# A change to a kernel

A Trainium2 kernel in raw Bass. Each change is traced through the code before it is run; then its result is given, and at the end why.

## The inputs

The reference program's inputs, by name, type and shape:

~~~text
L0_attn_x: float32 [8, 256, 256]
L0_attn_w_qkv: float32 [256, 768]
L0_attn_w_out: float32 [256, 256]
L0_attn_ln_scale: float32 [16]
L0_attn_ln_bias: float32 [16]
L0_ffn_gate_w: float32 [64, 256]
L0_ffn_experts_w1: float32 [64, 176, 256]
L0_ffn_experts_w2: float32 [64, 256, 176]
L0_ffn_shared_gate_up: float32 [704, 256]
L0_ffn_shared_down: float32 [256, 352]
L0_c: float32 [8, 256]
L0_wmod: float32 [256, 1536]
~~~

## The kernel

This version passes the check below. Parts that the changes do not touch are left out, as marked.

~~~python
from contextlib import ExitStack
import concourse.bass as bass
from concourse import mybir
ALU = mybir.AluOpType
ACT = mybir.ActivationFunctionType
F32 = mybir.dt.float32
F32R = mybir.dt.float32r
F16 = mybir.dt.float16
I32 = mybir.dt.int32
U32 = mybir.dt.uint32
AX_X = mybir.AxisListType.X
P = 128
B, N, E = 8, 256, 256
TOK = B * N
TILES = TOK // P
EC = E // P
HEADS, D = 16, 16
QK = 2 * E // P
GROUP = 512
TURNS = TOK // GROUP
S_RING, A_RING = 4, 3
UNITS = 16
TPG = GROUP // P
BPG = GROUP // N
NEXP, INNER, TOPK = 64, 176, 6
IC = 2
IP = INNER // IC
ROUTED_TILES = (TOK * TOPK + NEXP * (P - 1)) // P
RING = 4
SLOT_TILES = -(-ROUTED_TILES // RING) * RING
SHARED = 352
SH_CHUNKS = [(0, 128), (128, 128), (256, 96)]
EPS = 1e-5
CST = {}
# ... lines 35 to 39 left out
NCST = _at
HST = {}
_at = 0
for _name, _n in (("before", P), ("ones", P), ("exp_before", NEXP), ("exp_upto", NEXP),
                  ("tiles", SLOT_TILES), ("slots", P)):
    HST[_name] = (_at, _at + _n)
    _at += _n
NHST = _at
def build(nc, x, w_qkv, w_out, ln_cols, gate_t, w1_t, w2_t, gu_t, down_t, c_t, wmod, cst, hst, sel_d, out):
    with ExitStack() as ctx:
        def sb(name, shape, dt=F32):
            return ctx.enter_context(nc.sbuf_tensor(name, shape, dt))
        def sem(name):
            return ctx.enter_context(nc.semaphore(name))
        h2_dram = nc.dram_tensor("h2_rows", [TOK, E], F32, kind="Internal").ap()
        y_dram = nc.dram_tensor("expert_rows", [SLOT_TILES * P, E], F32, kind="Internal").ap()
        PS = ctx.enter_context(nc.psum_tensor("PS", [P, 8, 512], F32))
        cs = sb("cs", [P, NCST])
        hs = sb("hs", [P, NHST], F16)
        ln_col = sb("ln_col", [P, 2])
        wqkv_sb = sb("wqkv_sb", [P, EC, 3 * E])
        wout_sb = sb("wout_sb", [P, EC, E])
        gate_sb = sb("gate_sb", [P, EC, NEXP])
        mod_col = sb("mod_col", [P, 2, EC, B])
        mod_row = sb("mod_row", [P, B * 4 * E])
        x_all = sb("x_all", [P, TILES * E])
        h2T_all = sb("h2T_all", [P, EC, TOK])
        lg = sb("lg", [P, TILES * NEXP])
        mx = sb("mx", [P, TILES])
        zs = sb("zs", [P, TILES])
        p8 = sb("p8", [P, TILES, 8])
# ... lines 71 to 86 left out
        early_stack = ExitStack()
        def early(name, shape, dt=F32):
            return early_stack.enter_context(nc.sbuf_tensor(name, shape, dt))
        modulation_stack = ExitStack()
        def modulation(name, shape, dt=F32):
            return modulation_stack.enter_context(nc.sbuf_tensor(name, shape, dt))
        wmod_sb = modulation("wmod_sb", [P, EC, 6 * E])
        rows = modulation("rows", [B, 4, E])
        sel_sb = modulation("sel_sb", [B, B * P])
        cT = modulation("cT", [P, EC, B])
        silu_c = modulation("silu_c", [P, EC, B])
        rneg = modulation("rneg", [B, 2, E])
        rsgn = modulation("rsgn", [B, 2, E])
        modulation_stack.close()
        mod_now = early("mod_now", [P, 2, EC, BPG])
        st = early("st", [P, TPG, 6])
        mv = early("mv", [P, TPG, 2])
        sd = early("sd", [P, TPG])
        rstd = early("rstd", [P, TPG])
        xn = early("xn", [P, TPG, E])
        hT = early("hT", [P, EC, GROUP])
# ... lines 108 to 115 left out
        q_lo = early("q_lo", [P, 2, 2, GROUP], F32R)
        k_hi = early("k_hi", [P, 2, GROUP], F32R)
        k_lo = early("k_lo", [P, 2, GROUP], F32R)
        kk = early("kk", [P, 2, GROUP])
        v_sb = early("v_sb", [P, TPG, HEADS, D])
        va = early("va", [P, TPG, HEADS, 2, D + 1], F32R)
        s2 = early("s2", [P, S_RING, 2, 384])
        a_hi = early("a_hi", [P, A_RING, 2, 384], F32R)
        a_lo = early("a_lo", [P, A_RING, 2, 384], F32R)
        rows_av = early("rows_av", [2 * (D + 1), 2, 2, N])
        av = early("av", [P, 2 * 4, D + 1])
        rden = early("rden", [P, 2 * 4])
        o_sb = early("o_sb", [P, TPG, E])
        oT = early("oT", [P, 2, EC, P])
        gated = early("gated", [P, BPG, 2 * E])
        h2 = early("h2", [P, TPG, E])
        h2T = s2[:, 0:2, :, :].rearrange("p s r n -> p (s r n)")[:, 0:EC * GROUP].rearrange("p (c n) -> p c n", c=EC)
        early_stack.close()
        def late(name, shape, dt=F32):
            return ctx.enter_context(nc.sbuf_tensor(name, shape, dt))
        ex = late("ex", [P, TILES, NEXP])
        pr = late("pr", [P, TILES, NEXP + 2])
        rep = late("rep", [P, TILES, NEXP + 2])
        comb = late("comb", [P, TILES, NEXP])
        pos1 = late("pos1", [P, TILES, NEXP])
        mask = late("mask", [P, TILES, NEXP], F16)
        cum = late("cum", [P, TILES, NEXP], F16)
# ... lines 143 to 151 left out
        xgT = late("xgT", [P, 2, EC, P])
        w1b = late("w1b", [P, RING, EC, INNER])
        w2b = late("w2b", [IP, RING, IC, E])
        hx = late("hx", [IP, 2, IC, P])
        yb = late("yb", [P, RING, E])
        ki = late("ki", [P, 2, TOPK], U32)
        yg = late("yg", [P, 2, TOPK, E])
        acc = late("acc", [P, 2, E])
        def C(name, rows_=P):
            a, b = CST[name]
            return cs[0:rows_, a:b]
        def H(name, rows_=P):
            a, b = HST[name]
            return hs[0:rows_, a:b]
        ident = C("ident")
        s_wm = sem("modulation_weights_loaded")
# ... lines 168 to 170 left out
        s_x = sem("x_loaded")
        s_set = sem("buffers_set")
        s_silu = sem("silu_c_ready")
        s_modp = sem("mod_product")
        s_modc = sem("mod_columns")
        s_rowp = sem("rows_product")
        s_rows = sem("rows_ready")
        s_bc = sem("rows_broadcast")
        s_bce = sem("broadcast_copied")
        s_chain = sem("vector_steps")
        s_achain = sem("scalar_steps")
        s_turn = sem("vector_turn_steps")
        s_mv = sem("moments")
        s_sd = sem("deviation")
        s_xn = sem("normed")
# ... lines 186 to 221 left out
        s_h2d = sem("h2_stored")
        s_h2t = sem("h2_turned")
        s_h2T = sem("h2_turned_copied")
        s_h2k = sem("h2_turned_kept")
        s_lgp = sem("logits_product")
        s_lg = sem("logits_ready")
        s_ls = sem("logits_less_max")
# ... lines 229 to 262 left out
        s_wait = sem("waited")
        def then(eng, semaphore, value):
            eng.wait_ge(semaphore, value)
            eng.sem_inc(s_wait, 1)
        def project_out(pe, t, j):
            pe.wait_ge(s_oT, 4 * j + t + 1)
            for c in range(EC):
                last = nc.tensor.matmul(PS[:, 2 + t // 2, (t % 2) * E:(t % 2 + 1) * E], oT[:, t % 2, c, :],
                                        wout_sb[:, c, :], start=(c == 0), stop=(c == EC - 1))
            last.then_inc(s_ao, 1)
        def heads_norm(dve, j, idx, next_):
            v = nc.vector
            bb, f, par, _ = unit(2 * idx)
            dve.wait_ge(s_back, UNITS * j + 2 * idx + 2)
            if idx >= 1:
                dve.wait_ge(s_on, 8 * j + idx)
            o = PS[:, 6 + idx % 2, 0:2 * 4 * 2 * (D + 1)].rearrange("p (m a d) -> p m d a", a=2, d=D + 1)
            v.tensor_reduce(av[:, :, :], o, AX_X, ALU.add).then_inc(s_av4, 1)
            dve.wait_ge(s_av4, 8 * j + idx + 1)
            next_(v.reciprocal(rden[:, :], av[:, :, D]))
            dst = o_sb[:, 2 * bb:2 * bb + 2, f * P:(f + 1) * P].rearrange("p t (g a d) -> p t g a d", a=2, d=D)
            v.tensor_tensor(dst[:, :, :, par, :], av[:, :, 0:D].rearrange("p (t g) d -> p t g d", t=2),
                            rden[:, :].rearrange("p (t g) -> p t g", t=2).unsqueeze(3).broadcast_to([P, 2, 4, D]),
                            ALU.mult).then_inc(s_on, 1)
        def unit(n):
            return n // 8, n // 4 % 2, n // 2 % 2, n % 2
        N_W = 5
        block = ctx.enter_context(nc.Block())
        @block.sync
        def _(sp):
            sp.dma_start(cT[:, :, :], c_t.rearrange("(c p) b -> p c b", p=P)).then_inc(s_wm, 16)
            sp.dma_start(wmod_sb[:, :, :], wmod.rearrange("(c p) n -> p c n", p=P)).then_inc(s_wm, 16)
            sp.dma_start(sel_sb[:, :], sel_d).then_inc(s_wm, 16)
            sp.dma_start(cs[:, :], cst).then_inc(s_cst, 16)
            sp.dma_start(x_all[:, :].rearrange("p (t f) -> p t f", f=E),
                         x.rearrange("(t p) f -> p t f", p=P)).then_inc(s_x, 16)
            sp.dma_start(wqkv_sb[:, :, :], w_qkv.rearrange("(c p) n -> p c n", p=P)).then_inc(s_w, 16)
            sp.dma_start(ln_col[:, :], ln_cols).then_inc(s_w, 16)
            sp.dma_start(wout_sb[:, :, :], w_out.rearrange("(c p) n -> p c n", p=P)).then_inc(s_w, 16)
            sp.dma_start(gate_sb[:, :, :], gate_t.rearrange("(c p) n -> p c n", p=P)).then_inc(s_w, 16)
            sp.dma_start(hs[:, :], hst).then_inc(s_w, 16)
            with sp.Fori(0, TURNS) as j:
                then(sp, s_h2, 2 * j + 2)
                sp.dma_start(h2_dram[bass.ds(j * GROUP, GROUP), :].rearrange("(t p) f -> p t f", p=P),
                             h2[:, :, :]).then_inc(s_h2d, 16)
            sp.wait_ge(s_eo, 1)
            sp.wait_ge(s_h2d, 16 * TURNS + 16)
            sp.wait_ge(s_h2k, TURNS)
            sp.dma_start(gu_sb[:, :, :], gu_t.rearrange("(c p) n -> p c n", p=P)).then_inc(s_ws, 16)
            sp.dma_start(down_sb[:, 0:2, :], down_t[0:2 * P].rearrange("(c p) n -> p c n", p=P)).then_inc(s_ws, 16)
            sp.dma_start(down_sb[0:SHARED - 2 * P, 2, :], down_t[2 * P:SHARED]).then_inc(s_ws, 16)
            def load(tile, rnd, slot):
                e = sp.value_load(e_of[0:1, bass.ds(tile, 1)] if rnd is not None else e_of[0:1, tile:tile + 1],
                                  min_val=0, max_val=NEXP - 1)
                if rnd is not None:
                    then(sp, s_m1, tile - RING + 1)
                sp.dma_start(w1b[:, slot, :, :], w1_t[bass.ds(e, 1)].rearrange("a (c p) i -> p (a c) i", p=P))\
                    .then_inc(s_w1[slot], 16)
                if rnd is not None:
                    then(sp, s_m2, tile - RING + 1)
                sp.dma_start(w2b[:, slot, :, :], w2_t[bass.ds(e, 1)].rearrange("a (c p) h -> p (a c) h", p=IP))\
                    .then_inc(s_w2[slot], 16)
            for slot in range(RING):
                load(slot, None, slot)
            with sp.Fori(1, SLOT_TILES // RING) as r:
                for slot in range(RING):
                    load(r * RING + slot, r, slot)
            with sp.Fori(0, TILES // 2) as r:
                for b in range(2):
                    then(sp, s_final, 2 * r + b + 1)
                    sp.dma_start(out[bass.ds((2 * r + b) * P, P), :], acc[:, b, :]).then_inc(s_out[b], 16)
            for b in range(2):
                sp.wait_ge(s_out[b], 16 * (TILES // 2))
        @block.tensor
        def _(pe):
            mm = nc.tensor.matmul
            pe.wait_ge(s_silu, 1)
            pe.wait_ge(s_wm, 16 * 3)
            for kind in range(2):
                for c in range(EC):
                    at = (kind * EC + c) * B
                    for k in range(EC):
                        last = mm(PS[:, 0, at:at + B], wmod_sb[:, k, kind * E + c * P:kind * E + (c + 1) * P],
                                  silu_c[:, k, :], start=(k == 0), stop=(k == EC - 1))
            last.then_inc(s_modp, 1)
            for half in range(2):
                for k in range(EC):
                    last = mm(PS[0:B, 1 + half, :], silu_c[:, k, :],
                              wmod_sb[:, k, (2 + 2 * half) * E:(4 + 2 * half) * E], start=(k == 0), stop=(k == EC - 1))
            last.then_inc(s_rowp, 1)
            pe.wait_ge(s_rows, 1)
            pe.wait_ge(s_modc, 1)
            for b in range(B):
                for half in range(2):
                    n = 2 * b + half
                    if n >= 4:
                        pe.wait_ge(s_bce, n - 3)
                    mm(PS[:, 4 + n % 4, :], sel_sb[:, b * P:(b + 1) * P],
                       rows[:, 2 * half:2 * half + 2, :].rearrange("b k f -> b (k f)"),
                       start=True, stop=True).then_inc(s_bc, 1)
            pe.wait_ge(s_bce, 2 * B)
            pe.wait_ge(s_cst, 16)
            pe.wait_ge(s_w, 16 * N_W)
            with pe.Fori(0, TURNS) as j:
                for t in range(TPG):
                    pe.wait_ge(s_xn, TPG * j + t + 1)
                    for c in range(EC):
                        last = nc.tensor.transpose(PS[:, t // 2, c * N + t % 2 * P:c * N + (t % 2 + 1) * P], xn[:, t, c * P:(c + 1) * P], ident)
# ... lines 371 to 378 left out
                def values(t):
                    for k in range(EC):
                        last = mm(PS[:, t // 2, (t % 2) * E:(t % 2 + 1) * E], hT[:, k, t * P:(t + 1) * P],
                                  wqkv_sb[:, k, 2 * E:3 * E], start=(k == 0), stop=(k == EC - 1))
                    last.then_inc(s_v, 1)
                def centre(u):
                    pe.wait_ge(s_rope, 4 * j + u + 1)
                    if u >= 2:
                        pe.wait_ge(s_fin, 4 * j + u - 1)
                    mm(PS[:, 4 + u % 2, :], C("centre"), rc[:, u % 2, :], start=True, stop=False)
                    mm(PS[:, 4 + u % 2, :], C("centre_swap"), rs[:, u % 2, :], start=False, stop=True)\
                        .then_inc(s_cent, 1)
                def variance(u):
                    pe.wait_ge(s_sq, 4 * j + u + 1)
                    if u >= 2:
                        pe.wait_ge(s_qsd, 4 * j + u - 1)
                    mm(PS[:, 6 + u % 2, :], C("var"), sq[:, u % 2, :], start=True, stop=True).then_inc(s_var, 1)
                pe.wait_ge(s_hT, 4 * j + 4)
                proj(0)
                proj(1)
# ... lines 399 to 437 left out
                        def all_queries(a):
                            return bass.AP(a.tensor, a.offset, [list(a.ap[0]), [2 * P, 2], [1, P]])
# ... lines 440 to 507 left out
            def collect(n, b, first=False, final=False):
                pe.wait_ge(s_hot, n + 1)
                for k in range(TOPK):
                    last = mm(PS[:, 3, 0:SLOT_TILES], hot_s[:, b, k, :], hot_g[:, b, k, :],
                              start=(first and k == 0), stop=(final and k == TOPK - 1))
                last.then_inc(s_hotm, 1)
# ... lines 514 to 548 left out
            LOOPS = SLOT_TILES // RING - 1
            def step(g, q, r, **kw):
                turn(g + 1, q + (r + 1) // RING, (r + 1) % RING)
                inner(g, q + r // RING, r % RING)
                outer(g - 1, q + (r - 1) // RING, (r - 1) % RING, **kw)
# ... lines 554 to 562 left out
            pe.wait_ge(s_ws, 16 * 3)
            pe.wait_ge(s_h2k, TURNS)
            pe.wait_ge(s_yb, SLOT_TILES)
            def shared(j, first=False):
# ... lines 567 to 584 left out
            shared(0, first=True)
            with pe.Fori(1, TURNS) as j:
                shared(j)
        @block.scalar
        def _(act):
            a = nc.scalar.activation
            act.wait_ge(s_wm, 16 * 3)
            a(silu_c[:, :, :], cT[:, :, :], ACT.Silu).then_inc(s_silu, 1)
            for n in range(2 * B):
                act.wait_ge(s_bc, n + 1)
                a(mod_row[:, n * 2 * E:(n + 1) * 2 * E], PS[:, 4 + n % 4, :], ACT.Copy).then_inc(s_bce, 1)
            act.wait_ge(s_cst, 16)
            act.wait_ge(s_w, 16 * N_W)
            eps = C("eps")
            with act.Fori(0, TURNS) as j:
                act.wait_ge(s_mv, j + 1)
                a(sd[:, :], mv[:, :, 1], ACT.Sqrt, bias=eps).then_inc(s_sd, 1)
                act.wait_ge(s_now, j + 1)
                for bb in range(BPG):
                    act.wait_ge(s_xnT, 4 * j + 2 * bb + 2)
                    for c in range(EC):
                        a(hT[:, c, bb * N:(bb + 1) * N], PS[:, bb, c * N:(c + 1) * N], ACT.Identity,
                          bias=mod_now[:, 0, c, bb:bb + 1], scale=mod_now[:, 1, c, bb:bb + 1]).then_inc(s_hT, 1)
                def squares(u):
                    act.wait_ge(s_cent, 4 * j + u + 1)
                    if u >= 2:
                        act.wait_ge(s_var, 4 * j + u - 1)
                    a(sq[:, u % 2, :], PS[:, 4 + u % 2, :], ACT.Square).then_inc(s_sq, 1)
                def deviation(u):
                    act.wait_ge(s_var, 4 * j + u + 1)
                    if u >= 2:
                        act.wait_ge(s_fin, 4 * j + u - 1)
                    a(qsd[:, u % 2, :], PS[:, 6 + u % 2, :], ACT.Sqrt, bias=eps).then_inc(s_qsd, 1)
                def q_scale(u):
                    if u >= 1:
                        act.wait_ge(s_fin, 4 * j + u)
                    a(scaled[:, :], PS[:, 4 + u % 2, :], ACT.Identity, scale=ln_col[:, 0:1]).then_inc(s_scale, 1)
                def q_high(u):
                    act.wait_ge(s_fin, 4 * j + u + 1)
                    for par in range(2):
                        a(q_hi[:, par, u, :], q_sum[:, :], ACT.Identity, scale=C(("even", "odd")[par])).then_inc(s_qh, 1)
                def k_high(f):
                    act.wait_ge(s_kk, 2 * j + f + 1)
                    a(k_hi[:, f, :], kk[:, f, :], ACT.Identity).then_inc(s_kh, 1)
# ... lines 629 to 650 left out
                def high(n):
                    act.wait_ge(s_s4, UNITS * j + n + 1)
                    if n >= A_RING:
                        act.wait_ge(s_av, UNITS * j + n - A_RING + 1)
                    a(a_hi[:, n % A_RING, :, :], s2[:, n % S_RING, :, :], ACT.Identity).then_inc(s_hi, 1)
                def square(n):
                    act.wait_ge(s_sc, UNITS * j + n + 1)
                    if n >= S_RING:
                        act.wait_ge(s_lo, UNITS * j + n - S_RING + 1)
                    a(s2[:, n % S_RING, :, :], PS[:, 2 * (n % 2):2 * (n % 2) + 2, 0:384], ACT.Square).then_inc(s_s2, 1)
# ... lines 661 to 693 left out
            def store(tile, slot):
                act.wait_ge(s_yb, tile + 1)
                act.dma_start(y_dram[bass.ds(tile * P, P), :], yb[:, slot, :]).then_inc(s_yd[slot], 16)
            silu(0, 0, first=True)
            silu(1, 1, first=True)
# ... lines 699 to 722 left out
        def _(dve):
            v = nc.vector
            steps = [0]
            def link(ins):
                steps[0] += 1
                ins.then_inc(s_chain, 1)
                dve.wait_ge(s_chain, steps[0])
            dve.sem_inc(s_h2d, 16)
            dve.wait_ge(s_modp, 1)
            both = PS[:, 0, 0:2 * EC * B]
            v.tensor_copy(mod_col[:, 0, :, :].rearrange("p c b -> p (c b)"), both[:, 0:EC * B])
            v.tensor_scalar(mod_col[:, 1, :, :].rearrange("p c b -> p (c b)"), both[:, EC * B:2 * EC * B], 1.0, None,
                            ALU.add).then_inc(s_modc, 1)
            dve.wait_ge(s_rowp, 1)
            v.tensor_copy(rows[:, 0:2, :].rearrange("b k f -> b (k f)"), PS[0:B, 1, :])
            v.tensor_scalar(rows[:, 2, :], PS[0:B, 2, 0:E], 1.0, None, ALU.add)
            link(v.tensor_copy(rows[:, 3, :], PS[0:B, 2, E:2 * E]))
            gates = rows[:, 0:4:3, :]
            v.tensor_scalar(rneg[:, :, :], gates, -1.0, None, ALU.mult)
            link(v.tensor_scalar(rsgn[:, :, :], gates, 0.0, 2.0, ALU.is_ge, ALU.mult))
            link(v.tensor_tensor(rneg[:, :, :], gates, rneg[:, :, :], ALU.max))
            link(v.tensor_scalar(rneg[:, :, :], rneg[:, :, :], 0.25, None, ALU.max))
            link(v.tensor_scalar(rsgn[:, :, :], rsgn[:, :, :], -1.0, None, ALU.add))
            v.tensor_tensor(gates, rsgn[:, :, :], rneg[:, :, :], ALU.mult).then_inc(s_rows, 1)
            dve.wait_ge(s_x, 16)
            dve.wait_ge(s_cst, 16)
            dve.wait_ge(s_w, 16 * N_W)
            dve.wait_ge(s_modc, 1)
            dve.wait_ge(s_bce, 2 * B)
            v.memset(va[:, :, :, 0, D:D + 1].bitcast(F32).rearrange("p t h d -> p (t h) d"), 1.0)
            v.memset(va[:, :, :, 1, D:D + 1].bitcast(F32).rearrange("p t h d -> p (t h) d"), 0.0).then_inc(s_set, 1)
            PER = 24
            with dve.Fori(0, TURNS) as j:
                done = [0]
                def next_(ins):
                    done[0] += 1
                    ins.then_inc(s_turn, 1)
                    dve.wait_ge(s_turn, j * PER + done[0])
                def moments(ts):
                    for t in ts:
                        ins = v.bn_stats(st[:, t, :], x_all[:, bass.ds((TPG * j + t) * E, E)])
                    done[0] += 1
                    ins.then_inc(s_turn, 1)
                    then(dve, s_turn, j * PER + done[0])
                    for t in ts:
                        ins = v.bn_aggr(mv[:, t, :], st[:, t, :])
                    return ins
                moments(range(TPG)).then_inc(s_mv, 1)
                v.tensor_copy(mod_now[:, :, :, :].rearrange("p k c b -> p (k c) b"),
                              mod_col[:, :, :, :].rearrange("p k c b -> p (k c) b")[:, :, bass.ds(BPG * j, BPG)])\
# ... lines 773 to 775 left out
                for t in range(TPG):
                    v.tensor_scalar(xn[:, t, :], x_all[:, bass.ds((TPG * j + t) * E, E)], mv[:, t, 0:1],
                                    rstd[:, t:t + 1], ALU.subtract, ALU.mult).then_inc(s_xn, 1)
                cos = C("cos").unsqueeze(1).broadcast_to([P, BPG, N])
                sin = C("sin").unsqueeze(1).broadcast_to([P, BPG, N])
                def two(ap):
                    return ap.rearrange("p (b n) -> p b n", b=BPG)
                def rope(u):
# ... lines 784 to 786 left out
                    v.tensor_tensor(two(rc[:, u % 2, :]), two(PS[:, 2 + u % 2, :]), cos, ALU.mult)
                    v.tensor_tensor(two(rs[:, u % 2, :]), two(PS[:, 2 + u % 2, :]), sin, ALU.mult).then_inc(s_rope, 1)
                def q_shift(u):
                    dve.wait_ge(s_scale, 2 * j + u + 1)
# ... lines 791 to 793 left out
                    v.scalar_tensor_tensor(out=q_sum[:, :], in0=qsd[:, u % 2, :], scalar=ln_col[:, 1:2],
                                           in1=scaled[:, :], op0=ALU.mult, op1=ALU.add).then_inc(s_fin, 1)
                def q_low(u):
                    dve.wait_ge(s_qh, 4 * j + 2 * u + 2)
# ... lines 798 to 801 left out
                def k_norm(u):
                    dve.wait_ge(s_qsd, 4 * j + u + 1)
                    dve.wait_ge(s_fin, 4 * j + u)
                    next_(v.reciprocal(qrs[:, :], qsd[:, u % 2, :]))
                    v.tensor_tensor(kk[:, u - 2, :], PS[:, 4 + u % 2, :], qrs[:, :], ALU.mult).then_inc(s_fin, 1)
                rope(0)
                rope(1)
# ... lines 809 to 822 left out
                for n in range(UNITS):
                    dve.wait_ge(s_msk, UNITS * j + n + 1)
                    m = s2[:, n % S_RING, :, :].rearrange("p r n -> p (r n)")
                    v.tensor_tensor(m, m, m, ALU.mult).then_inc(s_s4, 1)
                    if n >= 1:
                        low(n - 1)
                    if n % 2 == 0 and n >= 6:
                        heads_norm(dve, j, n // 2 - 3, next_)
                low(UNITS - 1)
                for idx in range(UNITS // 2 - 3, UNITS // 2):
                    heads_norm(dve, j, idx, next_)
                for bb in range(BPG):
                    mrow = (BPG * j + bb) * 4 * E
                    def row(kind):
                        return mod_row[:, bass.ds(mrow + kind * E, E)].unsqueeze(1).broadcast_to([P, 2, E])
                    def tiles(ap):
                        return ap.rearrange("p (t f) -> p t f", t=2)
                    xs = tiles(x_all[:, bass.ds((TPG * j + 2 * bb) * E, 2 * E)])
                    dve.wait_ge(s_ao, 4 * j + 2 * bb + 2)
                    next_(v.tensor_tensor(tiles(gated[:, bb, :]), tiles(PS[:, 2 + bb, :]), row(0), ALU.mult))
                    v.tensor_tensor(xs, tiles(gated[:, bb, :]), xs, ALU.add).then_inc(s_turn, 1)
                    done[0] += 1
                    then(dve, s_turn, j * PER + done[0])
                    moments((2 * bb, 2 * bb + 1)).then_inc(s_mv2, 1)
                    dve.wait_ge(s_sd2, 2 * j + bb + 1)
                    next_(v.reciprocal(rstd[:, 2 * bb:2 * bb + 2], sd[:, 2 * bb:2 * bb + 2]))
                    if bb == 0:
# ... lines 850 to 853 left out
                    hh = h2[:, 2 * bb:2 * bb + 2, :]
                    ins.then_inc(s_turn, 1)
                    done[0] += 1
                    dve.wait_ge(s_turn, j * PER + done[0])
                    next_(v.tensor_tensor(hh, hh, row(2), ALU.mult))
                    v.tensor_tensor(hh, hh, row(1), ALU.add).then_inc(s_h2, 1)
                assert done[0] == PER, done[0]
            dve.wait_ge(s_lg, TURNS)
            v.memset(pr[:, :, NEXP:NEXP + 1], 8.0)
            v.memset(pr[:, :, NEXP + 1:NEXP + 2], 9.0)
            v.memset(cum[:, 0, :], 0.0)
            wide = [P, TILES, NEXP]
            lg3 = lg[:, :].rearrange("p (t e) -> p t e", t=TILES)
            link(v.tensor_reduce(mx[:, :], lg3, AX_X, ALU.max))
            v.tensor_tensor(ex[:, :, :], lg3, mx[:, :].unsqueeze(2).broadcast_to(wide), ALU.subtract).then_inc(s_ls, 1)
            dve.wait_ge(s_ex, 1)
            link(v.tensor_reduce(zs[:, :], ex[:, :, :], AX_X, ALU.add))
# ... lines 871 to 880 left out
            link(ins)
            v.tensor_scalar(mask[:, :, :], rep[:, :, 0:NEXP], -1.0, None, ALU.is_equal).then_inc(s_mask, 1)
            dve.wait_ge(s_mask, 1)
            for i in range(1, TILES):
                ins = v.tensor_tensor(cum[:, i, :], cum[:, i - 1, :], mask[:, i - 1, :], ALU.add)
                if i < TILES - 1:
                    link(ins)
            ins.then_inc(s_mask, 1)
            dve.wait_ge(s_n, 1)
            link(v.tensor_copy(n_col[:, :], PS[0:NEXP, 0, 0:1]))
# ... lines 891 to 896 left out
            link(v.tensor_copy(e_end[:, :], PS[0:NEXP, 3, 0:1]))
            v.tensor_scalar(e_cmp[:, :], H("tiles", NEXP), e_end[:, 0:1], None, ALU.is_ge).then_inc(s_ec, 1)
            dve.wait_ge(s_e, 1)
            link(v.tensor_scalar(e_row[:, :], PS[0:1, 4, 0:SLOT_TILES], float(NEXP - 1), None, ALU.min))
# ... lines 901 to 934 left out
            def copy_x(tile, slot, first=False):
                b = slot % 2
                dve.wait_ge(s_xt, tile + 1)
                if not first:
                    dve.wait_ge(s_m1, tile - 1)
                v.tensor_copy(xgT[:, b, :, :].rearrange("p c n -> p (c n)"), PS[:, b, 0:E]).then_inc(s_xT, 1)
            def copy_y(tile, rnd, slot, first=False):
                b = slot % 2
                dve.wait_ge(s_m2, tile + 1)
                if not first:
                    dve.wait_ge(s_yd[slot], 16 * rnd)
                v.tensor_copy(yb[:, slot, :], PS[:, 6 + b, 0:E]).then_inc(s_yb, 1)
            copy_x(0, 0, first=True)
# ... lines 948 to 963 left out
            link(v.tensor_tensor(comb[:, :, :], comb[:, :, :], mx[:, :].unsqueeze(2).broadcast_to(wide), ALU.mult))
            for k in range(TOPK):
                link(v.tensor_tensor(ex[:, :, :], pos1[:, :, :],
                                     slot8[:, :, k:k + 1].broadcast_to(wide), ALU.is_equal))
                link(v.tensor_tensor(ex[:, :, :], ex[:, :, :], comb[:, :, :], ALU.mult))
                link(v.tensor_reduce(wk[:, k, :], ex[:, :, :], AX_X, ALU.add))
            def combine(i, j, t, chain, first=False):
                b = t % 2
                rnd = 2 * j + t // 2
                dve.wait_ge(s_sp, i + 1)
                dve.wait_ge(s_yg[b], 16 * TOPK * (rnd + 1))
                if not first:
                    dve.wait_ge(s_out[b], 16 * rnd)
                for k in range(TOPK):
                    src = PS[:, 4 + t, 0:E] if k == 0 else acc[:, b, :]
                    ins = v.scalar_tensor_tensor(out=acc[:, b, :], in0=yg[:, b, k, :],
                                                 scalar=wk[:, k, bass.ds(i, 1)], in1=src,
                                                 op0=ALU.mult, op1=ALU.add)
                    if k < TOPK - 1:
                        chain(ins)
                ins.then_inc(s_acc, 1)
                dve.wait_ge(s_acc, i + 1)
                chain(v.tensor_tensor(acc[:, b, :], acc[:, b, :], mod_row[:, bass.ds((4 * rnd + 3) * E, E)],
                                      ALU.mult))
                v.tensor_tensor(acc[:, b, :], acc[:, b, :], x_all[:, bass.ds(i * E, E)], ALU.add)\
                    .then_inc(s_final, 1)
            def group(j, chain, first=False):
                for i, (c0, cn_) in enumerate(SH_CHUNKS):
                    n = 3 * j + i
                    dve.wait_ge(s_sg, n + 1)
                    if i == 0 and not first:
                        dve.wait_ge(s_sp, 4 * j)
                    v.tensor_tensor(sact[0:cn_, i, :], sg[0:cn_, i % 2, :], PS[0:cn_, 2 * (i % 2) + 1, :], ALU.mult)\
                        .then_inc(s_sa, 1)
                for t in range(TPG):
                    combine(4 * j + t, j, t, chain, first=first and t < 2)
# ... lines 1000 to 1002 left out
            with dve.Fori(1, TURNS) as j:
                count = [0]
                def linked(ins):
                    count[0] += 1
                    ins.then_inc(s_chain, 1)
                    dve.wait_ge(s_chain, j * per + before - per + count[0])
                group(j, linked)
                assert count[0] == per
        @block.gpsimd
        def _(pool):
            g = nc.gpsimd
            pool.wait_ge(s_set, 1)
            with pool.Fori(0, TURNS) as j:
                for i in range(2):
                    then(pool, s_vh, 2 * j + i + 1)
                    hd = "p t h d -> p (t h) d"
                    g.tensor_tensor(va[:, 2 * i:2 * i + 2, :, 1, 0:D].rearrange(hd),
                                    v_sb[:, 2 * i:2 * i + 2, :, :].rearrange(hd),
                                    va[:, 2 * i:2 * i + 2, :, 0, 0:D].bitcast(F32).rearrange(hd), ALU.subtract)\
                        .then_inc(s_va, 1)
                for f in range(2):
                    then(pool, s_fin, 4 * j + 2 + f + 1)
                    g.tensor_scalar(kk[:, f, :], kk[:, f, :], ln_col[:, 0:1], ln_col[:, 1:2], ALU.mult, ALU.add)\
                        .then_inc(s_kk, 1)
                    then(pool, s_kh, 2 * j + f + 1)
                    g.tensor_tensor(k_lo[:, f, :], kk[:, f, :], k_hi[:, f, :].bitcast(F32), ALU.subtract)\
                        .then_inc(s_kl, 1)
                for n in range(UNITS):
                    then(pool, s_s2, UNITS * j + n + 1)
                    m = s2[:, n % S_RING, :, 0:2 * P].rearrange("p r (a n) -> p r a n", a=2)
                    g.affine_select(out=m, in_=m, pattern=[[0, 2], [0, 2], [1, P]], compare_op=ALU.is_ge, fill=0.0,
                                    base=0, channel_multiplier=-1).then_inc(s_msk, 1)
                then(pool, s_h2T, j + 1)
                g.tensor_copy(h2T_all[:, :, bass.ds(j * GROUP, GROUP)], h2T[:, :, :]).then_inc(s_h2k, 1)
            pool.wait_ge(s_tok, 1)
            pool.wait_ge(s_h2d, 16 * TURNS + 16)
            def gather(index, slot):
                g.indirect_dma_start(out=xg[:, slot, :], out_offset=None, in_=h2_dram,
                                     in_offset=bass.IndirectOffsetOnAxis(ap=index, axis=0)).then_inc(s_xg[slot], 16)
            for slot in range(RING):
                gather(tok_of[:, slot:slot + 1], slot)
            with pool.Fori(1, SLOT_TILES // RING) as r:
                for slot in range(RING):
                    tile = RING * r + slot
                    then(pool, s_xt, tile - RING + 1)
                    g.tensor_copy(ti[:, slot:slot + 1], tok_of[:, bass.ds(tile, 1)]).then_inc(s_ti, 1)
                    then(pool, s_ti, tile - RING + 1)
                    gather(ti[:, slot:slot + 1], slot)
            pool.wait_ge(s_ystored, 1)
            pool.wait_ge(s_slots, 1)
            idx = slot_i[:, :].bitcast(U32)
            def choices(i, b):
                g.tensor_copy(ki[:, b, :], idx[:, bass.ds(8 * i, TOPK)]).then_inc(s_ki, 1)
                then(pool, s_ki, i + 1)
                for k in range(TOPK):
                    g.indirect_dma_start(out=yg[:, b, k, :], out_offset=None, in_=y_dram,
                                         in_offset=bass.IndirectOffsetOnAxis(ap=ki[:, b, k:k + 1], axis=0))\
                        .then_inc(s_yg[b], 16)
            choices(0, 0)
            choices(1, 1)
            with pool.Fori(1, TILES // 2) as r:
                for b in range(2):
                    then(pool, s_acc, 2 * r + b - 1)
                    choices(2 * r + b, b)
def constants():
    import numpy as np
    cst = np.zeros((P, NCST), np.float32)
    def put(name, a):
        lo, _ = CST[name]
        a = np.asarray(a, np.float32)
        cst[0:a.shape[0], lo:lo + a.shape[1]] = a
    head = np.arange(P) // D
    same = (head[:, None] == head[None, :]).astype(np.float32)
    centre = np.eye(P, dtype=np.float32) - same / np.float32(D)
    swap = np.arange(P) ^ (D // 2)
    put("ident", np.eye(P))
    put("centre", centre)
    put("centre_swap", centre[swap])
    put("var", same / np.float32(D))
    inv = (np.float32(1.0) / np.float32(10000.0) ** (np.arange(0, D, 2, dtype=np.float32) / np.float32(D))).astype(np.float32)
    ang = np.arange(N, dtype=np.float32)[None, :] * inv[:, None]
    half = np.arange(P) % (D // 2)
    first = (np.arange(P) % D < D // 2)[:, None]
    put("cos", np.cos(ang)[half])
    put("sin", np.where(first, np.sin(ang)[half], -np.sin(ang)[half]))
    put("even", (head % 2 == 0)[:, None])
    put("odd", (head % 2 == 1)[:, None])
    put("eps", np.full((P, 1), EPS))
    put("token", np.arange(P)[:, None] + P * np.arange(TILES)[None, :])
    put("steps", np.tile(P * np.arange(TOK // P)[None, :], (P, 1)))
    hst = np.zeros((P, NHST), np.float16)
    def put16(name, a):
        lo, _ = HST[name]
        a = np.asarray(a, np.float16)
        hst[0:a.shape[0], lo:lo + a.shape[1]] = a
    put16("before", np.triu(np.ones((P, P)), 1))
    put16("ones", np.ones((P, P)))
    put16("exp_before", np.triu(np.ones((NEXP, NEXP)), 1))
    put16("exp_upto", np.triu(np.ones((NEXP, NEXP)), 0))
    put16("tiles", np.tile(np.arange(SLOT_TILES)[None, :], (P, 1)))
    put16("slots", np.tile(np.arange(P)[None, :], (P, 1)))
    return cst, hst, np.repeat(np.eye(B, dtype=np.float32), P, axis=1)
def kernel(L0_attn_x, L0_attn_w_qkv, L0_attn_w_out, L0_attn_ln_scale, L0_attn_ln_bias, L0_ffn_gate_w,
           L0_ffn_experts_w1, L0_ffn_experts_w2, L0_ffn_shared_gate_up, L0_ffn_shared_down, L0_c, L0_wmod):
    import numpy as np
    import concourse.bacc as bacc
    from concourse.bass_utils import run_bass_kernel_spmd
    def lay(a):
        return np.ascontiguousarray(a)
    cst, hst, sel = constants()
    ln = np.stack([np.tile(np.asarray(L0_attn_ln_scale), P // D), np.tile(np.asarray(L0_attn_ln_bias), P // D)], axis=1)
    arrays = {
        "x": lay(L0_attn_x).reshape(TOK, E),
        "w_qkv": lay(L0_attn_w_qkv),
        "w_out": lay(L0_attn_w_out),
        "ln_cols": lay(ln),
        "gate_t": lay(np.asarray(L0_ffn_gate_w).T),
        "w1_t": lay(np.asarray(L0_ffn_experts_w1).transpose(0, 2, 1)),
        "w2_t": lay(np.asarray(L0_ffn_experts_w2).transpose(0, 2, 1)),
        "gu_t": lay(np.asarray(L0_ffn_shared_gate_up).T),
        "down_t": lay(np.asarray(L0_ffn_shared_down).T),
        "c_t": lay(np.asarray(L0_c).T),
        "wmod": lay(L0_wmod),
        "cst": cst,
        "hst": hst,
        "sel": sel,
    }
    nc = bacc.Bacc("TRN2", target_bir_lowering=False, num_devices=1)
    args = [nc.dram_tensor(name, a.shape, mybir.dt.from_np(a.dtype), kind="ExternalInput").ap()
            for name, a in arrays.items()]
    out = nc.dram_tensor("out", (TOK, E), F32, kind="ExternalOutput").ap()
    build(nc, *args, out)
    r = run_bass_kernel_spmd(nc, [arrays], core_ids=[0])
    return r.results[0]["out"].reshape(B, N, E)
~~~

## The check

Each version is built for the chip and then run in the instruction-level simulator with its race detector on. The run must end, and the outputs must be finite and agree with the reference within bounds. A version can fail by a data race, a semaphore race, a deadlock, NaN or inf, wrong values, a read of memory that it has not written, or a refusal by the build. The simulator fills memory that was never written with NaN and refuses most reads of bytes that still belong to an earlier tile.

## Change 1, to the kernel above

~~~diff
--- before.py
+++ after.py
@@ -45,12 +45,13 @@
     HST[_name] = (_at, _at + _n)
     _at += _n
 NHST = _at
-def build(nc, x, w_qkv, w_out, ln_cols, gate_t, w1_t, w2_t, gu_t, down_t, c_t, wmod, cst, hst, sel_d, out):
+def build(nc, x, w_qkv, w_out, ln_cols, gate_t, w1_t, w2_t, gu_t, down_t, c_t, wmod, cst, hst, out):
     with ExitStack() as ctx:
         def sb(name, shape, dt=F32):
             return ctx.enter_context(nc.sbuf_tensor(name, shape, dt))
         def sem(name):
             return ctx.enter_context(nc.semaphore(name))
+        rows_dram = nc.dram_tensor("modulation_rows", [B, 4 * E], F32, kind="Internal").ap()
         h2_dram = nc.dram_tensor("h2_rows", [TOK, E], F32, kind="Internal").ap()
         y_dram = nc.dram_tensor("expert_rows", [SLOT_TILES * P, E], F32, kind="Internal").ap()
         PS = ctx.enter_context(nc.psum_tensor("PS", [P, 8, 512], F32))
@@ -61,7 +62,6 @@
         wout_sb = sb("wout_sb", [P, EC, E])
         gate_sb = sb("gate_sb", [P, EC, NEXP])
         mod_col = sb("mod_col", [P, 2, EC, B])
-        mod_row = sb("mod_row", [P, B * 4 * E])
         x_all = sb("x_all", [P, TILES * E])
         h2T_all = sb("h2T_all", [P, EC, TOK])
         lg = sb("lg", [P, TILES * NEXP])
@@ -90,14 +90,17 @@
         modulation_stack = ExitStack()
         def modulation(name, shape, dt=F32):
             return modulation_stack.enter_context(nc.sbuf_tensor(name, shape, dt))
+        rows = modulation("rows", [B, 4, E])
+        gate_size = modulation("gate_size", [B, 2, E])
+        gate_sign = modulation("gate_sign", [B, 2, E])
         wmod_sb = modulation("wmod_sb", [P, EC, 6 * E])
-        rows = modulation("rows", [B, 4, E])
-        sel_sb = modulation("sel_sb", [B, B * P])
-        cT = modulation("cT", [P, EC, B])
-        silu_c = modulation("silu_c", [P, EC, B])
-        rneg = modulation("rneg", [B, 2, E])
-        rsgn = modulation("rsgn", [B, 2, E])
         modulation_stack.close()
+        h2 = early("h2", [P, TPG, E])
+        gated = early("gated", [P, BPG, 2 * E])
+        s2 = early("s2", [P, S_RING, 2, 384])
+        cT = early("cT", [P, EC, B])
+        silu_c = early("silu_c", [P, EC, B])
+        mod_row = early("mod_row", [P, BPG, 4 * E])
         mod_now = early("mod_now", [P, 2, EC, BPG])
         st = early("st", [P, TPG, 6])
         mv = early("mv", [P, TPG, 2])
@@ -119,7 +122,6 @@
         kk = early("kk", [P, 2, GROUP])
         v_sb = early("v_sb", [P, TPG, HEADS, D])
         va = early("va", [P, TPG, HEADS, 2, D + 1], F32R)
-        s2 = early("s2", [P, S_RING, 2, 384])
         a_hi = early("a_hi", [P, A_RING, 2, 384], F32R)
         a_lo = early("a_lo", [P, A_RING, 2, 384], F32R)
         rows_av = early("rows_av", [2 * (D + 1), 2, 2, N])
@@ -127,12 +129,11 @@
         rden = early("rden", [P, 2 * 4])
         o_sb = early("o_sb", [P, TPG, E])
         oT = early("oT", [P, 2, EC, P])
-        gated = early("gated", [P, BPG, 2 * E])
-        h2 = early("h2", [P, TPG, E])
         h2T = s2[:, 0:2, :, :].rearrange("p s r n -> p (s r n)")[:, 0:EC * GROUP].rearrange("p (c n) -> p c n", c=EC)
         early_stack.close()
         def late(name, shape, dt=F32):
             return ctx.enter_context(nc.sbuf_tensor(name, shape, dt))
+        yg = late("yg", [P, 2, TOPK, E])
         ex = late("ex", [P, TILES, NEXP])
         pr = late("pr", [P, TILES, NEXP + 2])
         rep = late("rep", [P, TILES, NEXP + 2])
@@ -155,8 +156,8 @@
         hx = late("hx", [IP, 2, IC, P])
         yb = late("yb", [P, RING, E])
         ki = late("ki", [P, 2, TOPK], U32)
-        yg = late("yg", [P, 2, TOPK, E])
         acc = late("acc", [P, 2, E])
+        gate_row = late("gate_row", [P, B, E])
         def C(name, rows_=P):
             a, b = CST[name]
             return cs[0:rows_, a:b]
@@ -174,9 +175,13 @@
         s_modp = sem("mod_product")
         s_modc = sem("mod_columns")
         s_rowp = sem("rows_product")
+        s_rowr = sem("rows_product_read")
         s_rows = sem("rows_ready")
+        s_rowd = sem("rows_stored_in_dram")
         s_bc = sem("rows_broadcast")
-        s_bce = sem("broadcast_copied")
+        s_gr = sem("gate_rows_broadcast")
+        s_xr = sem("rest_of_x_loaded")
+        s_pchain = sem("pool_steps")
         s_chain = sem("vector_steps")
         s_achain = sem("scalar_steps")
         s_turn = sem("vector_turn_steps")
@@ -292,16 +297,22 @@
         def _(sp):
             sp.dma_start(cT[:, :, :], c_t.rearrange("(c p) b -> p c b", p=P)).then_inc(s_wm, 16)
             sp.dma_start(wmod_sb[:, :, :], wmod.rearrange("(c p) n -> p c n", p=P)).then_inc(s_wm, 16)
-            sp.dma_start(sel_sb[:, :], sel_d).then_inc(s_wm, 16)
+            x_tiles = x_all[:, :].rearrange("p (t f) -> p t f", f=E)
+            sp.dma_start(x_tiles[:, 0:TPG, :], x[0:GROUP, :].rearrange("(t p) f -> p t f", p=P)).then_inc(s_x, 16)
             sp.dma_start(cs[:, :], cst).then_inc(s_cst, 16)
-            sp.dma_start(x_all[:, :].rearrange("p (t f) -> p t f", f=E),
-                         x.rearrange("(t p) f -> p t f", p=P)).then_inc(s_x, 16)
             sp.dma_start(wqkv_sb[:, :, :], w_qkv.rearrange("(c p) n -> p c n", p=P)).then_inc(s_w, 16)
             sp.dma_start(ln_col[:, :], ln_cols).then_inc(s_w, 16)
             sp.dma_start(wout_sb[:, :, :], w_out.rearrange("(c p) n -> p c n", p=P)).then_inc(s_w, 16)
             sp.dma_start(gate_sb[:, :, :], gate_t.rearrange("(c p) n -> p c n", p=P)).then_inc(s_w, 16)
             sp.dma_start(hs[:, :], hst).then_inc(s_w, 16)
+            sp.dma_start(x_tiles[:, TPG:TILES, :], x[GROUP:TOK, :].rearrange("(t p) f -> p t f", p=P)).then_inc(s_xr, 16)
+            sp.wait_ge(s_rows, 1)
+            sp.dma_start(rows_dram.rearrange("b (k f) -> b k f", k=4), rows[:, :, :]).then_inc(s_rowd, 16)
+            sp.wait_ge(s_rowd, 16)
             with sp.Fori(0, TURNS) as j:
+                sp.dma_start(mod_row[:, :, :].rearrange("p b f -> p (b f)"),
+                             rows_dram[bass.ds(BPG * j, BPG), :].rearrange("b f -> (b f)").unsqueeze(0)
+                             .broadcast_to([P, BPG * 4 * E])).then_inc(s_bc, 16)
                 then(sp, s_h2, 2 * j + 2)
                 sp.dma_start(h2_dram[bass.ds(j * GROUP, GROUP), :].rearrange("(t p) f -> p t f", p=P),
                              h2[:, :, :]).then_inc(s_h2d, 16)
@@ -311,6 +322,8 @@
             sp.dma_start(gu_sb[:, :, :], gu_t.rearrange("(c p) n -> p c n", p=P)).then_inc(s_ws, 16)
             sp.dma_start(down_sb[:, 0:2, :], down_t[0:2 * P].rearrange("(c p) n -> p c n", p=P)).then_inc(s_ws, 16)
             sp.dma_start(down_sb[0:SHARED - 2 * P, 2, :], down_t[2 * P:SHARED]).then_inc(s_ws, 16)
+            sp.dma_start(gate_row[:, :, :], rows_dram[:, 3 * E:4 * E].unsqueeze(0).broadcast_to([P, B, E]))\
+                .then_inc(s_gr, 16)
             def load(tile, rnd, slot):
                 e = sp.value_load(e_of[0:1, bass.ds(tile, 1)] if rnd is not None else e_of[0:1, tile:tile + 1],
                                   min_val=0, max_val=NEXP - 1)
@@ -337,7 +350,7 @@
         def _(pe):
             mm = nc.tensor.matmul
             pe.wait_ge(s_silu, 1)
-            pe.wait_ge(s_wm, 16 * 3)
+            pe.wait_ge(s_wm, 16 * 2)
             for kind in range(2):
                 for c in range(EC):
                     at = (kind * EC + c) * B
@@ -347,20 +360,10 @@
             last.then_inc(s_modp, 1)
             for half in range(2):
                 for k in range(EC):
-                    last = mm(PS[0:B, 1 + half, :], silu_c[:, k, :],
+                    last = mm(PS[0:B, 6 + half, :], silu_c[:, k, :],
                               wmod_sb[:, k, (2 + 2 * half) * E:(4 + 2 * half) * E], start=(k == 0), stop=(k == EC - 1))
             last.then_inc(s_rowp, 1)
-            pe.wait_ge(s_rows, 1)
             pe.wait_ge(s_modc, 1)
-            for b in range(B):
-                for half in range(2):
-                    n = 2 * b + half
-                    if n >= 4:
-                        pe.wait_ge(s_bce, n - 3)
-                    mm(PS[:, 4 + n % 4, :], sel_sb[:, b * P:(b + 1) * P],
-                       rows[:, 2 * half:2 * half + 2, :].rearrange("b k f -> b (k f)"),
-                       start=True, stop=True).then_inc(s_bc, 1)
-            pe.wait_ge(s_bce, 2 * B)
             pe.wait_ge(s_cst, 16)
             pe.wait_ge(s_w, 16 * N_W)
             with pe.Fori(0, TURNS) as j:
@@ -389,6 +392,8 @@
                     mm(PS[:, 4 + u % 2, :], C("centre_swap"), rs[:, u % 2, :], start=False, stop=True)\
                         .then_inc(s_cent, 1)
                 def variance(u):
+                    if u == 0:
+                        pe.wait_ge(s_rowr, 1)
                     pe.wait_ge(s_sq, 4 * j + u + 1)
                     if u >= 2:
                         pe.wait_ge(s_qsd, 4 * j + u - 1)
@@ -588,11 +593,10 @@
         @block.scalar
         def _(act):
             a = nc.scalar.activation
-            act.wait_ge(s_wm, 16 * 3)
+            act.wait_ge(s_wm, 16 * 2)
             a(silu_c[:, :, :], cT[:, :, :], ACT.Silu).then_inc(s_silu, 1)
-            for n in range(2 * B):
-                act.wait_ge(s_bc, n + 1)
-                a(mod_row[:, n * 2 * E:(n + 1) * 2 * E], PS[:, 4 + n % 4, :], ACT.Copy).then_inc(s_bce, 1)
+            act.wait_ge(s_rowp, 1)
+            a(rows[:, :, :].rearrange("b (i k) f -> b i (k f)", i=2), PS[0:B, 6:8, :], ACT.Copy).then_inc(s_rowr, 1)
             act.wait_ge(s_cst, 16)
             act.wait_ge(s_w, 16 * N_W)
             eps = C("eps")
@@ -733,22 +737,10 @@
             v.tensor_copy(mod_col[:, 0, :, :].rearrange("p c b -> p (c b)"), both[:, 0:EC * B])
             v.tensor_scalar(mod_col[:, 1, :, :].rearrange("p c b -> p (c b)"), both[:, EC * B:2 * EC * B], 1.0, None,
                             ALU.add).then_inc(s_modc, 1)
-            dve.wait_ge(s_rowp, 1)
-            v.tensor_copy(rows[:, 0:2, :].rearrange("b k f -> b (k f)"), PS[0:B, 1, :])
-            v.tensor_scalar(rows[:, 2, :], PS[0:B, 2, 0:E], 1.0, None, ALU.add)
-            link(v.tensor_copy(rows[:, 3, :], PS[0:B, 2, E:2 * E]))
-            gates = rows[:, 0:4:3, :]
-            v.tensor_scalar(rneg[:, :, :], gates, -1.0, None, ALU.mult)
-            link(v.tensor_scalar(rsgn[:, :, :], gates, 0.0, 2.0, ALU.is_ge, ALU.mult))
-            link(v.tensor_tensor(rneg[:, :, :], gates, rneg[:, :, :], ALU.max))
-            link(v.tensor_scalar(rneg[:, :, :], rneg[:, :, :], 0.25, None, ALU.max))
-            link(v.tensor_scalar(rsgn[:, :, :], rsgn[:, :, :], -1.0, None, ALU.add))
-            v.tensor_tensor(gates, rsgn[:, :, :], rneg[:, :, :], ALU.mult).then_inc(s_rows, 1)
             dve.wait_ge(s_x, 16)
             dve.wait_ge(s_cst, 16)
             dve.wait_ge(s_w, 16 * N_W)
             dve.wait_ge(s_modc, 1)
-            dve.wait_ge(s_bce, 2 * B)
             v.memset(va[:, :, :, 0, D:D + 1].bitcast(F32).rearrange("p t h d -> p (t h) d"), 1.0)
             v.memset(va[:, :, :, 1, D:D + 1].bitcast(F32).rearrange("p t h d -> p (t h) d"), 0.0).then_inc(s_set, 1)
             PER = 24
@@ -832,13 +824,14 @@
                 for idx in range(UNITS // 2 - 3, UNITS // 2):
                     heads_norm(dve, j, idx, next_)
                 for bb in range(BPG):
-                    mrow = (BPG * j + bb) * 4 * E
                     def row(kind):
-                        return mod_row[:, bass.ds(mrow + kind * E, E)].unsqueeze(1).broadcast_to([P, 2, E])
+                        return mod_row[:, bb, kind * E:(kind + 1) * E].unsqueeze(1).broadcast_to([P, 2, E])
                     def tiles(ap):
                         return ap.rearrange("p (t f) -> p t f", t=2)
                     xs = tiles(x_all[:, bass.ds((TPG * j + 2 * bb) * E, 2 * E)])
                     dve.wait_ge(s_ao, 4 * j + 2 * bb + 2)
+                    if bb == 0:
+                        dve.wait_ge(s_bc, 16 * j + 16)
                     next_(v.tensor_tensor(tiles(gated[:, bb, :]), tiles(PS[:, 2 + bb, :]), row(0), ALU.mult))
                     v.tensor_tensor(xs, tiles(gated[:, bb, :]), xs, ALU.add).then_inc(s_turn, 1)
                     done[0] += 1
@@ -857,8 +850,10 @@
                     dve.wait_ge(s_turn, j * PER + done[0])
                     next_(v.tensor_tensor(hh, hh, row(2), ALU.mult))
                     v.tensor_tensor(hh, hh, row(1), ALU.add).then_inc(s_h2, 1)
+                dve.wait_ge(s_xr, 16)
                 assert done[0] == PER, done[0]
             dve.wait_ge(s_lg, TURNS)
+            dve.wait_ge(s_h2k, TURNS)
             v.memset(pr[:, :, NEXP:NEXP + 1], 8.0)
             v.memset(pr[:, :, NEXP + 1:NEXP + 2], 9.0)
             v.memset(cum[:, 0, :], 0.0)
@@ -967,6 +962,8 @@
                                      slot8[:, :, k:k + 1].broadcast_to(wide), ALU.is_equal))
                 link(v.tensor_tensor(ex[:, :, :], ex[:, :, :], comb[:, :, :], ALU.mult))
                 link(v.tensor_reduce(wk[:, k, :], ex[:, :, :], AX_X, ALU.add))
+            dve.wait_ge(s_gr, 16)
+            gate_rows = gate_row[:, :, :].rearrange("p b f -> p (b f)")
             def combine(i, j, t, chain, first=False):
                 b = t % 2
                 rnd = 2 * j + t // 2
@@ -983,8 +980,7 @@
                         chain(ins)
                 ins.then_inc(s_acc, 1)
                 dve.wait_ge(s_acc, i + 1)
-                chain(v.tensor_tensor(acc[:, b, :], acc[:, b, :], mod_row[:, bass.ds((4 * rnd + 3) * E, E)],
-                                      ALU.mult))
+                chain(v.tensor_tensor(acc[:, b, :], acc[:, b, :], gate_rows[:, bass.ds(rnd * E, E)], ALU.mult))
                 v.tensor_tensor(acc[:, b, :], acc[:, b, :], x_all[:, bass.ds(i * E, E)], ALU.add)\
                     .then_inc(s_final, 1)
             def group(j, chain, first=False):
@@ -1011,6 +1007,19 @@
         @block.gpsimd
         def _(pool):
             g = nc.gpsimd
+            psteps = [0]
+            def plink(ins):
+                psteps[0] += 1
+                ins.then_inc(s_pchain, 1)
+                pool.wait_ge(s_pchain, psteps[0])
+            pool.wait_ge(s_rowr, 1)
+            gates = rows[:, 0:4:3, :]
+            g.tensor_scalar(rows[:, 2, :], rows[:, 2, :], 1.0, None, ALU.add)
+            plink(g.tensor_scalar(gate_sign[:, :, :], gates, 0.0, 2.0, ALU.is_ge, ALU.mult))
+            plink(g.tensor_scalar(gate_sign[:, :, :], gate_sign[:, :, :], -1.0, None, ALU.add))
+            plink(g.tensor_tensor(gate_size[:, :, :], gates, gate_sign[:, :, :], ALU.mult))
+            plink(g.tensor_scalar(gate_size[:, :, :], gate_size[:, :, :], 0.25, None, ALU.max))
+            g.tensor_tensor(gates, gate_sign[:, :, :], gate_size[:, :, :], ALU.mult).then_inc(s_rows, 1)
             pool.wait_ge(s_set, 1)
             with pool.Fori(0, TURNS) as j:
                 for i in range(2):
@@ -1101,7 +1110,7 @@
     put16("exp_upto", np.triu(np.ones((NEXP, NEXP)), 0))
     put16("tiles", np.tile(np.arange(SLOT_TILES)[None, :], (P, 1)))
     put16("slots", np.tile(np.arange(P)[None, :], (P, 1)))
-    return cst, hst, np.repeat(np.eye(B, dtype=np.float32), P, axis=1)
+    return cst, hst
 def kernel(L0_attn_x, L0_attn_w_qkv, L0_attn_w_out, L0_attn_ln_scale, L0_attn_ln_bias, L0_ffn_gate_w,
            L0_ffn_experts_w1, L0_ffn_experts_w2, L0_ffn_shared_gate_up, L0_ffn_shared_down, L0_c, L0_wmod):
     import numpy as np
@@ -1109,7 +1118,7 @@
     from concourse.bass_utils import run_bass_kernel_spmd
     def lay(a):
         return np.ascontiguousarray(a)
-    cst, hst, sel = constants()
+    cst, hst = constants()
     ln = np.stack([np.tile(np.asarray(L0_attn_ln_scale), P // D), np.tile(np.asarray(L0_attn_ln_bias), P // D)], axis=1)
     arrays = {
         "x": lay(L0_attn_x).reshape(TOK, E),
@@ -1125,7 +1134,6 @@
         "wmod": lay(L0_wmod),
         "cst": cst,
         "hst": hst,
-        "sel": sel,
     }
     nc = bacc.Bacc("TRN2", target_bir_lowering=False, num_devices=1)
     args = [nc.dram_tensor(name, a.shape, mybir.dt.from_np(a.dtype), kind="ExternalInput").ap()
~~~

### Trace

1. The hunks in order.
 - `build` loses `sel_d`. `rows_dram` [8, 1024] is added, and the permanent `mod_row` (32768 bytes per partition) goes.
 - The modulation stack becomes `rows`, `gate_size`, `gate_sign`, `wmod_sb`. `sel_sb`, `rneg` and `rsgn` go.
 - The early stack starts `h2`, `gated`, `s2`, `cT`, `silu_c`, `mod_row` (2 batches). Late starts with `yg` and ends with `gate_row`.
 - Semaphores: `s_rowr`, `s_rowd`, `s_gr`, `s_xr`, `s_pchain` in, `s_bce` out. `s_bc` now counts DMAs.
 - SP: x split in two, `rows` stored, `mod_row` loaded each turn, `gate_row` loaded.
 - PE: row product to banks 6 and 7, broadcast matmuls removed, `s_rowr` wait in `variance(0)`.
 - ACT copies banks 6:8 to `rows`. DVE loses the row arithmetic and waits on `s_bc`, `s_xr`, `s_h2k`, `s_gr`. Pool gains the gate arithmetic.
 - The host side drops `sel`.

2. Arguments. The dictionary now gives x, w_qkv, w_out, ln_cols, gate_t, w1_t, w2_t, gu_t, down_t, c_t, wmod, cst, hst: 13 entries for 13 parameters before `out`. `constants()` returns two values and two are unpacked.

3. Overlay addresses, in bytes from the base of the stacks. Modulation: `rows` 0–4096, `gate_size` 4096–6144, `gate_sign` 6144–8192, `wmod_sb` 2·1536·4 = 12288, so 8192–20480. Early: `h2` 0–4096, `gated` 4096–8192, `s2` 4·2·384·4 = 12288, so 8192–20480, `cT` 20480–20544, `silu_c` 20544–20608, `mod_row` 20608–28800. The overlaps are therefore `rows`/`h2`, gate scratch/`gated`, and `wmod_sb`/`s2`. Everything from `cT` onward touches no modulation bytes, so the early DMA into `cT`, the DVE memsets of `va` and the writes of `xn` and `hT` need no modulation wait.

4. Can `s2` be written while PE still reads `wmod_sb`? The first `s2` writer is ACT `square(0)`. ACT has passed `act.wait_ge(s_rowp, 1)`, attached to the last matmul that reads `wmod_sb`. The Trainium skill's TensorE page has matmuls complete in program order, so the column products are done too. The load itself was covered by `s_wm >= 32`, which is both DMAs on that semaphore.

5. Can `h2` or `gated` be written while `rows` or the scratch is live? In turn 0 DVE passes `dve.wait_ge(s_bc, 16 * j + 16)`, value 16, before its first `gated` write. That count comes from the `mod_row` DMA, which SP issues only after `s_rowd >= 16`, so the store out of `rows` has landed. The store followed `s_rows`, on Pool's last gate operation. The first `h2` writes lie in omitted lines, but they come after the bb = 0 gate product in DVE order. Both overlaps close.

6. Turn buffer `mod_row`. Turn 0 loads batches 0–1 and DVE waits 16. In turn 2 SP loads batches 4–5 after `then(sp, s_h2, 4)` at the end of turn 1, and DVE waits for 48. Turn 3 waits for 64. The last read of a turn is `row(1)` for bb = 1, and that same instruction increments `s_h2` to 2j+2. So the next load cannot overwrite a live row. Only one `s_bc` DMA is in flight at a time, so its partial increments cannot fill another's count. The load is issued before the `s_h2` wait of its own turn, so there is no cycle.

7. Row contents. PE writes wmod columns 2E:4E to bank 6 and 4E:6E to bank 7. ACT's destination has shape [8, 2, 512], as does `PS[0:B, 6:8, :]`. Half 0 becomes kinds 0–1 and half 1 kinds 2–3. Each matmul stays in one bank with 512 columns. A read over two banks is legal by the advanced-details page of the Trainium skill. `rows_dram` keeps b, then kind, then f, so `mod_row[:, bb, kind * E:...]` picks the old element.

8. Pool arithmetic. The operands are SBUF only, so Pool's lack of PSUM access is respected. For g = -0.1: sign is 0, then -1; size is 0.1, then 0.25; the gate is -0.25. For g = 0: sign is 2, then 1; size 0.25; the gate is 0.25. The old formula gives the same. Each read-after-write among `gates`, `gate_sign` and `gate_size` is separated by `plink`, with `s_pchain` values 1 to 4.
 The row 2 addition has no increment of its own. Is it finished when `s_rows` rises? It covers partitions 0–7, all core 0, as do the later operations. The GPSIMD page says a core starts its share of the next instruction after finishing its share of the last, so row 2 is finished before the gate operation that increments `s_rows`.

9. PSUM after the removed waits. Bank 0 is next written by the transposes, after `s_modc`, which follows both DVE reads of it. Banks 6 and 7 are next written by `variance(0)` and `variance(1)`, after `pe.wait_ge(s_rowr, 1)`. `centre` uses banks 4 and 5, `rope` reads 2 and 3, `values` uses 0 and 1. `proj` is partly omitted, but its consumer reads banks 2 and 3. DVE no longer reads banks 1 and 2 for the rows, and the broadcast matmuls into banks 4 to 7 with ACT's copies of them are gone, so in PSUM the lost `s_rows` and `s_bce` waits have nothing printed left to protect.

10. x in two parts. Turn 0 reads tiles 0–3, covered by `s_x >= 16`. The second DMA fills tiles 4–15. DVE waits `s_xr >= 16` at the end of turn 0, before the turn 1 `moments`, tiles 4–7. DVE's in-place residual writes in turn 0 touch only tiles 0–3, disjoint from the pending DMA.

11. Late overlays. `yg` 0–12288, `ex` 12288–16384, `pr` 4224 bytes to 20608, `rep` to 24832, `comb` to 28928. `h2T` is the first 4096 bytes of `s2`, 8192–12288, and lies wholly under `yg`. Does a DVE late write hit a live read? `ex` and `pr` cover the rest of `s2`, whose Pool accesses end before `s_h2k = 4`, newly waited, and whose ACT reads in `high` precede the attention results DVE has consumed. `rep` and `comb` cover `mod_row`, read only by DVE, with its final DMA complete at `s_bc = 64`. `yg` itself is filled only after `s_ystored` and `s_slots`, with Pool already past `s_h2d = 80` and its own `s_h2k`. The new `s_h2k` wait cannot deadlock: Pool needs only turn results already issued.

12. `gate_row`. SP issues it after `s_eo`, `s_h2d >= 80` and `s_h2k >= 4`, so the turns are over. Its DRAM source was complete at `s_rowd`. DVE waits `s_gr >= 16` before `combine`. For tile i = 4j+t, `rnd = 2j + t // 2` is the batch: j = 3, t = 3 gives 7 and offset 7·256, the last row of 8·256. Its values are kind 3, as before.

13. Space and semaphores. Permanent storage falls by 32768 bytes. Late grows by 8192, and early gains the 8192 of `mod_row` plus 128 for `cT` and `silu_c`. Both peaks fall. Four semaphores net are added, each with its own counter.

14. Weighing. No fault follows from the printed lines. The riskiest new access is DVE's first write over `rows` and its scratch, closed by `dve.wait_ge(s_bc, 16 * j + 16)` behind SP's `s_rowd` wait. What is left is omitted code touching banks 6 and 7 early, or a builder rule on the new Pool operations. The forecast is a pass.

Verdict before the run: it passes the check (chance of passing: 85 in 100).

### Result

The version passed the check.

## Why change 1 passed

A near version failed with a data race:

~~~text
RaceCondition: Single-core race (core 0)
WRITE(ex) without proper synchronization with prior op READ(h2) that updates h2_stored to 80, but this WRITE only waited on h2_stored >= 64. The prior op is SDMA packets on HWDGE queue of SP (qSPDynamicHW) engines 0,1,2,3,4,5,6,7,8,9,10,11,12,13,14,15 (#18 on engine 0).
Prior Instruction I-87 :  SP DMACopy out=[dt.float32@h2_rows_set:R[SP_tmp_85][[256, 128], [32768, 4], [1, 256]], R64[SP_bcreg1_lo:SP_bcreg1_hi]] in=[dt.float32@h2_set:[[1024, 128], [256, 4], [1, 256]], R64[SP_bcreg1_lo:SP_bcreg1_hi]] queue=qSPDynamicHW mode=Copy oob_is_err=True cce_op=AluOpType.bypass single_packet=False ant_dge_precooked=True  update:S[h2_stored]+=16
[cut]
~~~

From that version to this one:

~~~diff
--- before.py
+++ after.py
@@ -134,4 +134,5 @@
         def late(name, shape, dt=F32):
             return ctx.enter_context(nc.sbuf_tensor(name, shape, dt))
+        yg = late("yg", [P, 2, TOPK, E])
         ex = late("ex", [P, TILES, NEXP])
         pr = late("pr", [P, TILES, NEXP + 2])
@@ -156,5 +157,4 @@
         yb = late("yb", [P, RING, E])
         ki = late("ki", [P, 2, TOPK], U32)
-        yg = late("yg", [P, 2, TOPK, E])
         acc = late("acc", [P, 2, E])
         gate_row = late("gate_row", [P, B, E])
~~~

The fragile place is the last turn's store from `h2` to `h2_dram`. DVE adds 16 to `s_h2d` at the start and each of the four stores adds 16, so only 80 proves that the last read of `h2` has ended.

DVE's first late writes follow `dve.wait_ge(s_lg, TURNS)` and `dve.wait_ge(s_h2k, TURNS)`. Neither covers that store. `h2` takes bytes 0–4096 of the overlay. In the near version `ex` came first in late and took the same 4096 bytes. The message names that pair: WRITE(ex) against the SP DMA's READ(h2), with 64 waited on and 80 needed.

Here `yg = late("yg", [P, 2, TOPK, E])` comes first and takes 0–12288, so `ex` starts at 12288, inside `s2`. What now lies over `h2` is filled only by Pool's indirect DMAs. Pool issues them after `pool.wait_ge(s_h2d, 16 * TURNS + 16)`, which is 80. `yg` also covers `gated` and `h2T`. The rule, that a byte rewritten by an engine or by a DMA of another queue needs its last DMA reader known complete, as by a wait on that DMA's full count, comes from the message and from the Trainium skill's DMA page, by which only the full count means completion.

On a chip. No chip run of this version is shown, and a pass in the simulator leaves that open.

The trace in hindsight. The forecast was right. Step 11 decided it: it puts `yg` at 0–12288 and `ex` at 12288–16384, and has `yg` filled only "with Pool already past `s_h2d = 80`". With `h2` at 0–4096 from step 3, that closes the failing pair, though step 11 never names the last `h2` store as the danger and step 14 ranks the turn 0 overlay higher. 

Step 5 rests on left-out lines for the first `h2` write, step 9 for `proj`, and step 11 for the attention results that DVE consumed. The pass settles, for the checker, step 14's doubts about banks 6 and 7 and about the builder's view of the Pool operations.

To carry over. When a change reorders buffers in overlaid SBUF stacks, work out which new buffer falls on the source of the last outgoing DMA, and check that its first writer, if an engine or a DMA of another queue, waits for that DMA's full count, including any initial increment, or for an increment issued behind such a wait.
